# A change to a kernel

A Trainium2 kernel in raw Bass. Each change is traced through the code before it is run; then its result is given, and at the end why.

## The inputs

The reference program's inputs, by name, type and shape:

~~~text
L0_attn_hidden_states: float32 [8, 256, 256]
L0_attn_in_proj_w: float32 [4640, 256]
L0_attn_z_bias: float32 [256]
L0_attn_conv_w: float32 [4352, 4]
L0_attn_conv_b: float32 [4352]
L0_attn_D: float32 [32]
L0_attn_out_proj_w: float32 [256, 256]
L0_attn_norm1_w: float32 [256]
L0_attn_norm2_w: float32 [256]
L0_attn_gate_w: float32 [1024, 256]
L0_attn_up_w: float32 [1024, 256]
L0_attn_down_w: float32 [256, 1024]
L0_ffn_W: float32 [256, 256]
L0_ffn_gate_w: float32 [8, 256]
L0_ffn_A: float32 [8, 16, 256]
L0_ffn_B: float32 [8, 256, 16]
L1_attn_Wq: float32 [256, 256]
L1_attn_bq: float32 [256]
L1_attn_Wk: float32 [256, 256]
L1_attn_bk: float32 [256]
L1_attn_Wv: float32 [256, 256]
L1_attn_bv: float32 [256]
L1_attn_Wo: float32 [256, 256]
L1_attn_bo: float32 [256]
L1_ffn_router_w: float32 [64, 256]
L1_ffn_router_bias: float32 [64]
L1_ffn_gate_w: float32 [64, 64, 256]
L1_ffn_up_w: float32 [64, 64, 256]
L1_ffn_down_w: float32 [64, 256, 64]
L1_ffn_sh_gate_w: float32 [2, 256, 256]
L1_ffn_sh_up_w: float32 [2, 256, 256]
L1_ffn_sh_down_w: float32 [2, 256, 256]
~~~

## The kernel

This version passes the check below. Parts that the changes do not touch are left out, as marked.

~~~python
from contextlib import ExitStack
import concourse.bass as bass
from concourse import mybir
ALU = mybir.AluOpType
ACT = mybir.ActivationFunctionType
AX = mybir.AxisListType
F32 = mybir.dt.float32
BF16 = mybir.dt.bfloat16
U32 = mybir.dt.uint32
P = 128
D = 256
DC = D // P
SEQ = 256
TOKENS = 8 * SEQ
GROUP = 512
ROUNDS = TOKENS // GROUP
TILES = GROUP // P
SEQS = GROUP // SEQ
EPS = 1e-5
HEADS = 32
STATE = 64
HEADDIM = D // HEADS
TAPS = 4
PAIRS = HEADS // 2
# ... lines 25 to 27 left out
TRI = 3 * P
FF = 1024
# ... lines 30 to 33 left out
E1, TOPK, F1, CAP = 64, 4, 64, 32
SHF = 512
SLOTS = E1 * CAP
# ... lines 37 to 39 left out
EGROUPS = E1 // EG
class BankPlan:
    def __init__(self, banks, full, drained):
        self.banks, self.full_sems, self.drained_sems = banks, full, drained
        self.place, self.count = {}, [0] * len(banks)
        self.base = [0] * len(banks)
    def use(self, key, bank):
        if key in self.place:
            raise ValueError(f"{key} has its bank already")
        self.place[key] = (bank, self.count[bank])
        self.count[bank] += 1
# ... lines 51 to 54 left out
    def before(self, key, r):
        b, n = self.place[key]
        return self.drained_sems[b], self.value(b, n, r) + 1
    def full(self, key, r):
        b, n = self.place[key]
        return self.full_sems[b], self.value(b, n + 1, r)
    def drained(self, key, r):
        b, n = self.place[key]
        return self.drained_sems[b], self.value(b, n + 1, r) + 1
    def fills(self, key):
        return self.full_sems[self.place[key][0]]
    def drains(self, key):
        return self.drained_sems[self.place[key][0]]
class Signal:
    def __init__(self, sem, per):
        self.sem, self.per = sem, per
    def at(self, r, n):
        return r * self.per + n
def sandwich(nc, A, out):
    with ExitStack() as ctx:
        def sb(name, shape, dt=F32):
            return ctx.enter_context(nc.sbuf_tensor(name, shape, dt))
        def sem(name):
            return ctx.enter_context(nc.semaphore(name))
        consts_cast = sem("consts_cast")
        settled = sem("settled")
        def settle(eng):
            eng.sem_inc(settled, 1)
        def signal(name, per):
            return Signal(sem(name), per)
        banks = [ctx.enter_context(nc.psum_tensor(f"bank{i}", [P, 512], F32)) for i in range(8)]
        full = [sem(f"bank_full{i}") for i in range(8)]
# ... lines 87 to 107 stand in the diff
        chan = sb("chan", [P, DC, 8])
        kbias = sb("kbias", [P, DC, 2])
        qbias = sb("qbias", [P, DC])
# ... lines 111 to 126 left out
        cstage = h1[:, :, :].rearrange("p (a t) d -> p a (t d)", a=2)
        x1 = sb("x1", [P, TILES, D])
        tmp = sb("tmp", [P, TILES, D])
# ... lines 130 to 142 left out
        hf = sb("hf", [P, FF // P, GROUP])
        xc = sb("xc", [P, DC, GROUP])
        sz = sb("sz", [P, DC, GROUP])
        yg = sb("yg", [P, DC, GROUP])
        x_pad = sb("x_pad", [P, TILES, QUADS * P + 32])
        bc = hf[:, 0:6, :].rearrange("p (s w) l -> p s w l", s=3)
        dec = sb("dec", [P, 6, TRI])
        sc = sb("sc", [P, 4, TRI])
# ... lines 151 to 158 stand in the diff
        mx = sb("mx", [P, TILES, 8])
        ix = sb("ix", [P, TILES, 8], U32)
        ixf0 = sb("ixf0", [P, TILES, 2])
        ixf = xf[:, :, D:D + TOPK]
        row_of = sb("row_of", [P, TILES])
        own_expert = sb("own_expert", [P, EGROUPS])
# ... lines 165 to 187 left out
        before = sb("before", [P, TILES + 1, E1], BF16)
# ... lines 189 to 193 left out
        plan = BankPlan(banks, full, drained)
# ... lines 195 to 204 left out
        for c in range(DC):
            plan.use(("XT", c), 2 + c)
        uses = [(p, b, e) for p in range(PAIRS) for b in range(SEQS) for e in range(2)]
        for p in range(PAIRS):
            for w in range(2):
                if p != 1:
                    plan.use(("BC", p, w), w)
# ... lines 212 to 219 stand in the diff
            plan.use(("T", "ffn", j), 2 + j)
        for f in range(FF // P):
            plan.use(("G", f), 4 + f % 2)
            plan.use(("U", f), f % 2)
        for j in range(2):
            plan.use(("F", j), 2 + j)
# ... lines 226 to 248 left out
        for j in range(2):
            for g in range(SHF // P // 2):
                plan.use(("SG", g, j), g)
                plan.use(("SU", g, j), 2 + g)
        for j in range(2):
            plan.use(("SD", j), 4 + j)
        plan.use("pos", 6)
        for j in range(2):
# ... lines 257 to 262 stand in the diff
        consts_in = sem("consts_in")
        w_sem = {k: sem("in_" + k) for k in ("out", "ffn", "lora", "att", "moe")}
# ... lines 265 to 271 left out
        ahead_var = signal("ahead_var", 2)
        ahead_rstd = signal("ahead_rstd", 2)
        mix_ready = signal("mix_ready", 2)
        u_ready = signal("u_ready", 8)
        tap0 = signal("tap0", 34)
        dt_abs = signal("dt_abs", 1)
# ... lines 278 to 284 stand in the diff
        hw_ready = signal("hw_ready", 2)
        lora_top = signal("lora_top", 2)
        lora_exp = signal("lora_exp", 2)
        lora_added = signal("lora_added", TILES)
        lora_lg = signal("lora_lg", TILES)
        nmax_ready = signal("nmax_ready", 32)
        probs = signal("probs", 32)
        o_added = signal("o_added", 32)
        top_ready = signal("top_ready", 1)
        top_exp = signal("top_exp", 1)
        chosen_ready = signal("chosen_ready", 1)
        sidx_ready = signal("sidx_ready", 1)
# ... lines 297 to 303 stand in the diff
        EROUNDS = EGROUPS // ESLOTS
        EPAIRS = ESLOTS // 2
# ... lines 306 to 324 left out
        tail = BankPlan(banks, full, drained)
        tail.base = [ROUNDS * n + b for n, b in zip(plan.count, plan.base)]
# ... lines 327 to 345 left out
        def load_experts(sp, s, g):
            sp.dma_start(egu[s], A["w_egu"][:, :, bass.ds(g * EG, EG), :]).then_inc(e_in[s], 16)
# ... lines 348 to 471 left out
        def tail_vector(dve):
# ... lines 473 to 490 left out
            def gate(s, r):
                dve.wait_ge(e_silu.sem, e_silu.at(r, s + 1))
                dve.tensor_tensor(eh[s % 2], esg[s % 2], tail[("GU", s)][:, F1:P], ALU.mult)\
                    .then_inc(tail.drains(("GU", s)), 1)
            def results(s, r):
                dve.wait_ge(*tail.full(("YO", s), r))
                if r * 2 + s // 4 > 0:
                    dve.wait_ge(y_out[s % 4], 16 * (r * 2 + s // 4))
                dve.tensor_copy(yt[s % 4], tail[("YO", s)][:, 0:D]).then_inc(tail.drains(("YO", s)), 1)
# ... lines 500 to 509 left out
            def link(ins):
                count[0] += 1
                ins.then_inc(chain2.sem, 1)
                dve.wait_ge(chain2.sem, count[0])
            def finish(i):
                s = i % TILES
                dve.wait_ge(rstd2.sem, i + 1)
                dve.wait_ge(stored[i % 2], CREDIT + 16 * (i // 2))
# ... lines 518 to 520 left out
            for i in range(TOKENS // P):
# ... lines 522 to 532 left out
                settle(dve)
                link(dve.bn_aggr(mv[:, s, :], stats[:, s, :]))
                dve.tensor_scalar(ve[:, s:s + 1], mv[:, s, 1:2], EPS, None, ALU.add).then_inc(var2.sem, 1)
# ... lines 536 to 541 stand in the diff
        @block.sync
        def _(sp):
            for b in drained:
                sp.sem_inc(b, 1)
            for free in (stored_round, *stored):
# ... lines 547 to 555 stand in the diff
            for lo, hi, landed in zip(edges, edges[1:], w_proj):
                sp.dma_start(w_in[:, :, lo:hi], A["w_in"][:, :, lo:hi]).then_inc(landed, 16)
                if landed is w_proj[1]:
                    sp.wait_ge(w_proj[0], 16)
            sp.dma_start(w_out[:, :, :], A["w_out"]).then_inc(w_sem["out"], 16)
            sp.dma_start(w_gu[:, :, :], A["w_gu"]).then_inc(w_sem["ffn"], 16)
            sp.dma_start(w_dn[:, :, :], A["w_dn"]).then_inc(w_sem["ffn"], 16)
            sp.dma_start(w_lora[:, :, :], A["w_lora"]).then_inc(w_sem["lora"], 16)
            sp.dma_start(w_lb[:, :], A["w_lb"]).then_inc(w_sem["lora"], 16)
            sp.dma_start(w_att[:, :, :, :], A["w_att"]).then_inc(w_sem["att"], 16)
            sp.dma_start(att_rows[:, :, :], A["att_rows"].broadcast_to([P, 2, D])).then_inc(w_sem["att"], 16)
            sp.dma_start(w_rt[:, :, :], A["w_rt"]).then_inc(w_sem["moe"], 16)
            sp.dma_start(rt_bias[:, :], A["rt_bias"].broadcast_to([P, E1])).then_inc(w_sem["moe"], 16)
            sp.dma_start(w_sgu[:, :, :], A["w_sgu"]).then_inc(w_sem["moe"], 16)
            sp.dma_start(w_sdn[:, :, :], A["w_sdn"]).then_inc(w_sem["moe"], 16)
            sp.wait_ge(pads_zero, 7)
            for g in range(SLOTS // GROUP - 1):
                sp.dma_start(xg_dram[g * GROUP:(g + 1) * GROUP, :].rearrange("(t p) d -> p t d", p=P),
                             xf[:, :, :]).then_inc(zero_filled, 16)
# ... lines 575 to 580 stand in the diff
                sp.dma_start(x3_dram[tok(r), :].rearrange("(t p) d -> p t d", p=P),
                             x1[:, :, :]).then_inc(stored_round, 16)
                for j in range(2):
                    sp.wait_ge(*plan.drained(("SD", j), r))
                settle(sp)
# ... lines 586 to 596 stand in the diff
                load_experts(sp, s, s)
            store(ROUNDS - 1)
            sp.wait_ge(x_in, 16 * (ROUNDS + 1))
            tail_sync(sp)
        def transposes(pe, stage, n, src, j, r):
# ... lines 602 to 606 left out
            pe.wait_ge(*plan.before(key, r))
# ... lines 608 to 611 left out
            mm.then_inc(plan.fills(key), 1)
        def linear(pe, key, w, cols, r):
            pe.wait_ge(*plan.before(key, r))
# ... lines 615 to 617 left out
            mm.then_inc(plan.fills(key), 1)
        def first_linears(pe, stage, parts, r, turned_round):
            for j in range(2):
                pe.wait_ge(*plan.drained(("T", stage, j), turned_round))
                tokens = slice(j * HALF, (j + 1) * HALF)
                for key, w, cols in parts:
                    if j == 0:
                        pe.wait_ge(*plan.before(key, r))
                    n = cols.stop - cols.start
                    for k in range(DC):
                        mm = pe.matmul(plan[key][0:n, tokens], w[:, k, cols], uT[:, k, tokens],
                                       start=k == 0, stop=k == DC - 1)
                    if j == 1:
# ... lines 631 to 645 stand in the diff
            pe.wait_ge(w_proj[0], 16)
            with pe.Fori(0, ROUNDS) as r:
                x_cols = [slice(D + c * P, D + (c + 1) * P) for c in range(DC)]
                first_linears(pe, "mix", [("dt", w_in, slice(2 * D, 2 * D + HEADS)), (("X", 0), w_in, x_cols[0])],
# ... lines 650 to 657 left out
                pe.wait_ge(cum_ready.sem, cum_ready.at(r, 1))
                pe.wait_ge(*plan.before("cumT", r))
# ... lines 660 to 663 left out
                mm.then_inc(plan.fills("cumT"), 1)
# ... lines 665 to 668 left out
                for c in range(DC):
                    pe.wait_ge(*plan.drained(("X", c), r))
                    pe.wait_ge(*plan.before(("XT", c), r))
                    for t in range(TILES):
# ... lines 673 to 688 stand in the diff
                    rows = slice(e * STATE, (e + 1) * STATE)
                    B, C = bc[rows, p % 3, 0, :], bc[rows, p % 3, 1, :]
                    o = b * SEQ
                    pe.matmul(plan[key][:, 0:SEQ], B[:, o:o + P], C[:, o:o + SEQ], start=True, stop=True)
                    return key, lambda: pe.matmul(plan[key][:, SEQ:TRI], B[:, o + P:o + SEQ],
                                                  C[:, o + P:o + SEQ], start=True, stop=True)
                def add_y(ns):
                    for n in ns:
                        pe.wait_ge(*plan.drained(("CB", *uses[n]), r))
                    for i in range(2):
                        for n in ns:
# ... lines 700 to 704 left out
                            if i == 0:
                                pe.matmul(y[:, o:o + SEQ], x_block(2 * b, q, hq), s[:, 0:SEQ],
                                          start=False, stop=False, skip_group_check=True)
                            else:
                                pe.matmul(y[:, o + P:o + SEQ], x_block(2 * b + 1, q, hq),
                                          s[:, SEQ:TRI], start=False, stop=True,
                                          skip_group_check=True).then_inc(y_added.sem, 1)
# ... lines 712 to 719 stand in the diff
                    for n in ns:
                        pe.wait_ge(*plan.before(("CB", *uses[n]), r))
                    for key, second in [products(n) for n in ns]:
                        second().then_inc(plan.fills(key), 1)
                    if p + 2 < PAIRS:
# ... lines 725 to 727 left out
                    if g == 1:
                        for c in range(DC):
                            pe.wait_ge(*plan.before(("Y", c), r))
                            pe.matmul(plan[("Y", c)][:, :], zeros_bf[:, 0:P], zeros_bf[:, :], start=True,
                                      stop=False, skip_group_check=True).then_inc(plan.fills(("Y", c)), 1)
# ... lines 733 to 736 left out
                for j in range(2):
                    pe.wait_ge(*plan.before(("O", j), r))
                for c in range(DC):
                    pe.wait_ge(yg_ready.sem, yg_ready.at(r, c + 1))
                    for j in range(2):
# ... lines 742 to 746 left out
                        if c == DC - 1:
                            mm.then_inc(plan.fills(("O", j)), 1)
# ... lines 749 to 758 left out
                for j in range(2):
                    pe.wait_ge(*plan.before(("F", j), r))
# ... lines 761 to 893 left out
                def shared_hidden(j):
                    for g in range(SHF // P // 2):
                        for name, o in (("SG", 2 * g * P), ("SU", SHF + 2 * g * P)):
                            key = (name, g, j)
                            pe.wait_ge(*plan.before(key, r))
# ... lines 899 to 904 left out
                            mm.then_inc(plan.fills(key), 1)
                def shared_down(j):
                    for g in range(SHF // P // 2):
                        pe.wait_ge(*plan.drained(("SU", g, j), r))
                    pe.wait_ge(*plan.before(("SD", j), r))
# ... lines 910 to 914 left out
                    mm.then_inc(plan.fills(("SD", j)), 1)
# ... lines 916 to 921 left out
                pe.wait_ge(*plan.before("pos", r))
                for t in range(TILES):
                    pe.matmul(plan["pos"][:, t * E1:(t + 1) * E1], earlier[:, :], chosen[:, t, :],
                              start=True, stop=False)
                    mm = pe.matmul(plan["pos"][:, t * E1:(t + 1) * E1], ones_bf[:, :], before[:, t, :],
                                   start=False, stop=True)
                mm.then_inc(plan.fills("pos"), 1)
                shared_down(1)
                for j in range(2):
                    transposes(pe, "mix", 0, u, j, r)
# ... lines 932 to 938 stand in the diff
                cols = slice(j * HALF, (j + 1) * HALF)
                if scale is None:
# ... lines 941 to 946 left out
                ins.then_inc(plan.drains(key), 1)
# ... lines 948 to 950 left out
            with act.Fori(0, ROUNDS) as r:
                def first_tap(key, dst, j):
                    act.wait_ge(*plan.full(key, r))
                    act.activation(dst, plan[key][:, :], ACT.Identity, bias=conv_b[:, j:j + 1],
                                   scale=conv_w[:, j, TAPS - 1:TAPS]).then_inc(tap0.sem, 1)
                act.wait_ge(*plan.full("dt", r))
                act.activation(sp_a[:, :], plan["dt"][0:HEADS, :], ACT.Abs).then_inc(dt_abs.sem, 1)
                act.wait_ge(dt_abs.sem, dt_abs.at(r, 1))
                act.activation(sp_b[:, :], sp_a[:, :], ACT.Exp, scale=-1.0).then_inc(exp_dt.sem, 1)
                act.wait_ge(exp_dt.sem, exp_dt.at(r, 1))
                act.activation(sp_a[:, :], sp_b[:, :], ACT.Ln, bias=1.0).then_inc(dt_log.sem, 1)
# ... lines 962 to 965 left out
                act.wait_ge(*plan.full("cumT", r))
                act.activation(cum_tok[:, :, :], plan["cumT"][:, 0:TILES * HEADS]
                               .rearrange("p (t h) -> p t h", t=TILES), ACT.Copy)\
                                   .then_inc(plan.drains("cumT"), 1)
                for c in range(DC):
                    key = ("Z", c)
                    act.wait_ge(*plan.full(key, r))
                    act.activation(sz[:, c, :], plan[key][:, :], ACT.Silu, bias=chan[:, c, 0:1])\
                        .then_inc(plan.drains(key), 1)
# ... lines 975 to 977 left out
                for c in range(DC):
                    act.wait_ge(*plan.full(("XT", c), r))
# ... lines 980 to 984 left out
                    ins.then_inc(plan.drains(("XT", c)), 1)
                act.wait_ge(*plan.drained("cumT", r))
                for p in range(PAIRS):
                    for i in range(4):
# ... lines 989 to 1006 stand in the diff
                        act.wait_ge(*plan.drained(("O", t // 2), r))
                    act.activation(tmp[:, t, :], h1[:, t, :], ACT.Square, scale=1.0 / 16,
# ... lines 1009 to 1011 left out
                def silu_gate(gk, uk, f):
                    act.wait_ge(*plan.full((gk, f), r))
                    if f >= 2:
                        act.wait_ge(*plan.drained((uk, f - 2), r))
                    act.activation(sg[:, f % 2, :], plan[(gk, f)][:, :], ACT.Silu)\
                        .then_inc(plan.drains((gk, f)), 1)
                for f in range(FF // P):
                    silu_gate("G", "U", f)
                for j in range(2):
                    turned("lora", j, r)
                    if j == 1:
                        act.wait_ge(lora_top.sem, lora_top.at(r, 1))
                        act.activation(wk[:, H[0], 0:2], wk[:, H[0], 0:2], ACT.Exp).then_inc(lora_exp.sem, 1)
                    for t in (2 * j, 2 * j + 1):
                        act.wait_ge(*plan.full(("L", t), r))
                        act.activation(lg0[:, t, :], plan[("L", t)][:, D:D + EXPERTS0], ACT.Copy)\
                            .then_inc(lora_lg.sem, 1)
                for j in range(2):
                    if j == 1:
                        act.wait_ge(lora_top.sem, lora_top.at(r, 2))
                        act.activation(wk[:, H[1], 0:2], wk[:, H[1], 0:2], ACT.Exp).then_inc(lora_exp.sem, 1)
                    act.wait_ge(*plan.full(("LT", j), r))
                    act.activation(hwT[:, j * HALF:(j + 1) * HALF], plan[("LT", j)][:, 0:HALF],
                                   ACT.Copy).then_inc(plan.drains(("LT", j)), 1)
                for j in range(2):
                    turned("att", j, r)
                for c in range(DC):
                    act.wait_ge(*plan.full(("Q", c), r))
                    act.activation(qT[:, c, :], plan[("Q", c)][:, :], ACT.Identity,
                                   bias=qbias[:, c:c + 1], scale=0.25).then_inc(plan.drains(("Q", c)), 1)
                    act.wait_ge(*plan.full(("K", c), r))
                    act.activation(kT[0][:, c, :], plan[("K", c)][:, :], ACT.Identity,
                                   bias=kbias[:, c, 0:1], scale=parity[:, 0:1])
                    act.activation(kT[1][:, c, :], plan[("K", c)][:, :], ACT.Identity,
                                   bias=kbias[:, c, 1:2], scale=parity[:, 1:2])\
                                       .then_inc(plan.drains(("K", c)), 1)
# ... lines 1048 to 1052 left out
                for n in range(32 + 4):
                    if n < 32:
# ... lines 1055 to 1057 left out
                        for i, cols in enumerate((slice(0, P), slice(P, TRI))):
                            ins = act.activation(pr[:, n % 6, cols], plan[("S", n)][:, cols], ACT.Exp,
                                                 bias=nmax[:, n % 4, i:i + 1], accum_out=esum[:, n % 4, i:i + 1])
# ... lines 1061 to 1073 left out
                def shared_silu(j):
                    for g in range(SHF // P // 2):
                        act.wait_ge(*plan.full(("SG", g, j), r))
                        if j == 1:
                            act.wait_ge(*plan.drained(("SU", g, 0), r))
                        act.activation(sg[:, g, :], plan[("SG", g, j)][:, :], ACT.Silu)\
                            .then_inc(plan.drains(("SG", g, j)), 1)
                def shared_sum(j):
                    act.wait_ge(*plan.full(("SD", j), r))
                    act.activation(tmp[:, H[j], :], plan[("SD", j)][:, :]
                                   .rearrange("p (t d) -> p t d", t=2), ACT.Copy)\
                                       .then_inc(plan.drains(("SD", j)), 1)
# ... lines 1086 to 1093 left out
                act.activation(wk[:, :, :], lk[:, :, :], ACT.Exp).then_inc(top_exp.sem, 1)
# ... lines 1095 to 1098 left out
        def _(pool):
# ... lines 1100 to 1109 left out
            pool.memset(tmp[:, :, :], 0.0).then_inc(pads_zero, 1)
            pool.memset(x_pad[:, :, :], 0.0).then_inc(pads_zero, 1)
            pool.memset(v_pad[:, :, :, :, :], 0.0).then_inc(pads_zero, 1)
            pool.memset(before[:, :, :], 0.0).then_inc(pads_zero, 1)
            pool.memset(xf[:, :, 0:D], 0.0).then_inc(pads_zero, 1)
            pool.memset(xf[:, :, D:XROW], -1.0).then_inc(pads_zero, 1)
            pool.wait_ge(pads_zero, 7)
# ... lines 1117 to 1129 stand in the diff
                        out=xg_dram, out_offset=bass.IndirectOffsetOnAxis(ap=sidx[:, i:i + 1], axis=0),
                        in_=xf[:, i // TOPK, :], in_offset=None, bounds_check=SLOTS - 1,
                        oob_is_err=False).then_inc(scattered, 16)
            tail_pool(pool)
        @block.vector
        def _(dve):
# ... lines 1136 to 1168 left out
            ahead_second_variance(0)
            for j in range(2):
# ... lines 1171 to 1185 stand in the diff
                dve.tensor_scalar(qbias[:, c:c + 1], chan[:, c, 4:5], 0.25, None, ALU.mult)
            dve.memset(stats[:, 0, 0:1], 0.0).then_inc(consts_cast, 1)
            dve.wait_ge(consts_cast, 1)
            dve.wait_ge(pads_zero, 7)
            with dve.Fori(0, ROUNDS) as r:
                count = [0]
                def link(ins):
                    count[0] += 1
                    ins.then_inc(chain.sem, 1)
                    dve.wait_ge(chain.sem, chain.at(r, count[0]))
# ... lines 1196 to 1236 left out
                def tap(s, chunks):
                    for n, (key, dst, j) in enumerate(chunks):
# ... lines 1239 to 1241 left out
                        else:
                            dve.wait_ge(chain.sem, chain.at(r, last_tap[0]))
                    for n, (key, dst, j) in enumerate(chunks):
# ... lines 1245 to 1248 left out
                        if s < TAPS - 1:
                            ins.then_inc(chain.sem, 1)
                            count[0] += 1
                            last_tap[0] = count[0]
                        else:
                            ins.then_inc(plan.drains(key), 1)
# ... lines 1255 to 1257 left out
                dve.wait_ge(*plan.full("dt", r))
                dt = plan["dt"][0:HEADS, :]
                dve.wait_ge(dt_log.sem, dt_log.at(r, 1))
                dve.scalar_tensor_tensor(sp_b[:, :], dt, 0.0, sp_a[:, :], ALU.max, ALU.add)\
                    .then_inc(plan.drains("dt"), 1)
                dve.wait_ge(*plan.drained("dt", r))
                for b in range(SEQS):
                    ins = dve.tensor_tensor_scan(cumP[:, b * SEQ:(b + 1) * SEQ], ones[0:HEADS, :],
# ... lines 1266 to 1281 stand in the diff
                    tap(s, [bc_chunk(0, w) for w in range(2)])
                for s in range(1, TAPS - 1):
                    tap(s, [bc_chunk(1, w) for w in range(2)])
                def output(c):
                    dve.wait_ge(y_added.sem, y_added.at(r, 32 * (c + 1)))
                    dve.scalar_tensor_tensor(yg[:, c, :], xc[:, c, :], chan[:, c, 1:2], plan[("Y", c)][:, :],
                                             ALU.mult, ALU.add).then_inc(plan.drains(("Y", c)), 1)
                    dve.wait_ge(*plan.drained(("Y", c), r))
                    dve.tensor_tensor(yg[:, c, :], yg[:, c, :], sz[:, c, :], ALU.mult).then_inc(yg_ready.sem, 1)
                for n in range(4 * PAIRS):
                    if n == 2 * PAIRS + 6:
# ... lines 1293 to 1299 stand in the diff
                    dve.tensor_tensor(sc[:, n % 4, :], dec[:, n % 4, :], plan[key][:, 0:TRI],
                                      ALU.mult).then_inc(plan.drains(key), 1)
                    if n == 1:
                        tap(TAPS - 1, [bc_chunk(1, w) for w in range(2)])
                    if e == 1 and n >= 2 and uses[n - 2][0] + 2 < PAIRS:
# ... lines 1305 to 1311 left out
                for j in range(2):
                    dve.wait_ge(*plan.full(("O", j), r))
                    dve.tensor_tensor(half_of(h1, j), plan[("O", j)][:, :], half_of(hn, j), ALU.add)\
                        .then_inc(plan.drains(("O", j)), 1)
# ... lines 1316 to 1321 left out
                def gate(gk, uk, f):
                    dve.wait_ge(*plan.drained((gk, f), r))
                    dve.wait_ge(*plan.full((uk, f), r))
                    dve.tensor_tensor(hf[:, f, :], sg[:, f % 2, :], plan[(uk, f)][:, :], ALU.mult)\
                        .then_inc(plan.drains((uk, f)), 1)
                for f in range(FF // P):
                    gate("G", "U", f)
                for j in range(2):
                    dve.wait_ge(*plan.full(("F", j), r))
                    dve.tensor_tensor(half_of(h1, j), plan[("F", j)][:, :], half_of(h1, j), ALU.add)\
                        .then_inc(plan.drains(("F", j)), 1)
# ... lines 1333 to 1338 left out
                    norm(tiles(x1, H[j]), u, H[j]).then_inc(u_ready.sem, 1)
# ... lines 1340 to 1376 left out
                for j in range(2):
# ... lines 1378 to 1380 left out
                    for t in (2 * j, 2 * j + 1):
                        dve.scalar_tensor_tensor(x1[:, t, :], plan[("L", t)][:, 0:D], rs[:, t:t + 1], x1[:, t, :],
                                                 ALU.mult, ALU.add).then_inc(plan.drains(("L", t)), 1)
# ... lines 1384 to 1386 left out
                    norm(tiles(x1, H[j]), u, H[j]).then_inc(u_ready.sem, 1)
# ... lines 1388 to 1390 left out
                for j in range(2):
                    dve.wait_ge(*plan.full(("V", j), r))
# ... lines 1393 to 1397 left out
                    ins.then_inc(plan.drains(("V", j)), 1)
                def attended(j):
                    dve.wait_ge(*plan.full(("W", j), r))
                    dve.tensor_tensor(h1[:, H[j], :],
                                      plan[("W", j)][:, :].rearrange("p (t d) -> p t d", t=2),
                                      att_rows[:, 1, :].unsqueeze(1).broadcast_to([P, 2, D]),
                                      ALU.add).then_inc(plan.drains(("W", j)), 1)
# ... lines 1405 to 1408 left out
                def attended_norm(j):
                    answered()
                    link(add_scaled(j, tiles(h1, H[j]), x1))
                def routed_moments(j):
                    keep_shift(j)
                    moments(tiles(x1, H[j]), H[j])
                    ask(mv[:, H[j], 1], H[j])
# ... lines 1416 to 1422 stand in the diff
                    if n == 2:
                        ahead_stats(r + 1)
# ... lines 1425 to 1444 left out
                    if n < 32:
                        dve.wait_ge(*plan.full(("S", n), r))
# ... lines 1447 to 1463 left out
                def shared_gate(j, g):
                    dve.wait_ge(*plan.drained(("SG", g, j), r))
                    dve.wait_ge(*plan.full(("SU", g, j), r))
# ... lines 1467 to 1509 left out
          .unsqueeze(2).broadcast_to([P, TILES, TOPK, E1]), ALU.mult).then_inc(plan.drains("pos"), 1)
# ... lines 1511 to 1523 left out
                dve.tensor_tensor(lk[:, :, :], lk[:, :, :],
                                  wsum[:, :].unsqueeze(2).broadcast_to([P, TILES, TOPK]),
                                  ALU.subtract).then_inc(top_ready.sem, 1)
# ... lines 1527 to 1535 left out
def _layouts(np, i):
# ... lines 1537 to 1545 left out
    low = np.where(q >= k, 0.0, -1e30).astype(f)
# ... lines 1547 to 1550 left out
    pairs = 512 + state.reshape(16, 1, 128) + 2048 * np.arange(2)[None, :, None]
    proj_rows = np.concatenate([np.arange(512), np.arange(4608, 4640), pairs.ravel()])
    gu = np.concatenate([i["L1_ffn_gate_w"], i["L1_ffn_up_w"]], 1)
    a = {
        "x": np.ascontiguousarray(i["L0_attn_hidden_states"].reshape(-1, 256)),
# ... lines 1556 to 1567 stand in the diff
        "conv_b": np.ascontiguousarray(i["L0_attn_conv_b"][conv_rows].reshape(34, 128).T),
        "w_in": chunks(i["L0_attn_in_proj_w"][proj_rows].T),
        "w_out": chunks(i["L0_attn_out_proj_w"].T),
        "w_gu": chunks(np.concatenate([i["L0_attn_gate_w"], i["L0_attn_up_w"]], 0).T),
# ... lines 1572 to 1599 left out
~~~

## The check

Each version is built for the chip and then run in the instruction-level simulator with its race detector on. The run must end, and the outputs must be finite and agree with the reference within bounds. A version can fail by a data race, a semaphore race, a deadlock, NaN or inf, wrong values, a read of memory that it has not written, or a refusal by the build. The simulator fills memory that was never written with NaN and refuses most reads of bytes that still belong to an earlier tile.

## Change 1, to the kernel above

~~~diff
--- before.py
+++ after.py
@@ -87,21 +87,19 @@
         drained = [sem(f"bank_drained{i}") for i in range(8)]
         xg_dram = nc.dram_tensor("xg_dram", (SLOTS, XROW), F32, kind="Internal").ap()
         y_dram = nc.dram_tensor("y_dram", (TOKENS * TOPK, D), F32, kind="Internal").ap()
+        cum_dram = nc.dram_tensor("cum_dram", (HEADS, GROUP), F32, kind="Internal").ap()
         x3_dram = nc.dram_tensor("x3_dram", (TOKENS, D), F32, kind="Internal").ap()
         sh_dram = nc.dram_tensor("sh_dram", (TOKENS, D), F32, kind="Internal").ap()
         ident = sb("ident", [P, P])
         ident_bf = sb("ident_bf", [P, P], BF16)
-        keyq_mask = sb("keyq_mask", [P, 2 * P], BF16)
         qkey_mask = sb("qkey_mask", [P, 2 * P], BF16)
         earlier = sb("earlier", [P, P], BF16)
         ones_bf = sb("ones_bf", [P, P], BF16)
         zeros_bf = sb("zeros_bf", [P, 512], BF16)
-        neg_sel = sb("neg_sel", [96, HEADS], BF16)
         ones = sb("ones", [P, SEQ])
         iota = sb("iota", [P, E1])
         half = sb("half", [P, TILES])
         parity = sb("parity", [P, 2])
-        neg_in = sb("neg_in", [96, HEADS])
         w_in = sb("w_in", [P, DC, PROJ])
         conv_w = sb("conv_w", [P, 34, TAPS])
         conv_b = sb("conv_b", [P, 34])
@@ -151,8 +149,13 @@
         sp_a = hf[0:HEADS, 6, :]
         sp_b = hf[0:HEADS, 7, :]
         cumP = hf[0:HEADS, 5, :]
-        mid0 = sb("mid0", [HEADS, GROUP], BF16)
-        cum3 = sb("cum3", [96, SEQS, TRI], BF16)
+        spare_row = sb("spare_row", [P, 2 * SEQ])
+        rows_of = [x1[:, 2 * i:2 * i + 2, :].rearrange("p t d -> p (t d)") for i in range(2)] \
+            + [tmp[:, 2 * i:2 * i + 2, :].rearrange("p t d -> p (t d)") for i in range(2)] \
+            + [hf[:, 6, :], hf[:, 7, :], spare_row[:, :],
+               dec[:, 4:6, :].rearrange("p n l -> p (n l)")[:, 0:2 * SEQ]]
+        crow = [x.rearrange("p (e l) -> p e l", e=2) for x in rows_of]
+        CROWS = len(crow)
         cum_tok = sb("cum_tok", [P, TILES, HEADS])
         sg = xc
         lg0 = sb("lg0", [P, TILES, EXPERTS0])
@@ -212,8 +215,7 @@
         for p in range(PAIRS):
             for b in range(SEQS):
                 for e in range(2):
-                    plan.use(("A", p, b, e), 2 + e)
-                    plan.use(("CB", p, b, e), 4 + e)
+                    plan.use(("CB", p, b, e), 2 + 2 * b + e)
         for j in range(2):
             plan.use(("O", j), j)
         for j in range(2):
@@ -257,6 +259,7 @@
             plan.use(("T", "mix", j), j)
             plan.base[j] = 1
         CREDIT = 16
+        ZERO_FILL = 16 * (SLOTS // GROUP - 1 + TOKENS * TOPK // GROUP)
         ALL = slice(0, TILES)
         H = [slice(0, 2), slice(2, 4)]
         POWERS = [H[0], H[1]] + 3 * [H[0], H[0], H[1], H[1]]
@@ -278,7 +281,10 @@
         dt_log = signal("dt_log", 1)
         exp_dt = signal("exp_dt", 1)
         cum_ready = signal("cum_ready", 1)
-        cum3_ready = signal("cum3_ready", 1)
+        cum_out = sem("cum_out")
+        crow_in = [sem(f"crow_in{i}") for i in range(CROWS)]
+        decayed = signal("decayed", 64)
+        masked = signal("masked", 64)
         y_added = signal("y_added", 64)
         yg_ready = signal("yg_ready", DC)
         sumsq = signal("sumsq", TILES)
@@ -297,7 +303,7 @@
         scattered = sem("scattered")
         stored_round = sem("stored_round")
         zero_filled = sem("zero_filled")
-        chain = signal("dve_chain", 178)
+        chain = signal("dve_chain", 173)
         x3_ready = signal("x3_ready", 2)
         ahead_chain = signal("ahead_chain", 7)
         ESLOTS = 8
@@ -536,6 +542,8 @@
                 if i >= 1:
                     finish(i - 1)
             finish(TOKENS // P - 1)
+        def head_of(p, e):
+            return 4 * (2 * (p // 4) + e) + p % 4
         block = ctx.enter_context(nc.Block())
         def tok(r, n=GROUP, o=0):
             return bass.ds(r * GROUP + o, n)
@@ -547,9 +555,9 @@
                 sp.sem_inc(free, CREDIT)
             sp.dma_start(xin[:, :, :], A["x"][0:GROUP, :].rearrange("(t p) d -> p t d", p=P)).then_inc(x_in, 16)
             for dst, name in ((ident[:, :], "ident"), (iota[:, :], "iota"), (parity[:, :], "parity"),
-                              (cstage[:, 0, 0:2 * P], "keyq_mask"), (cstage[:, 1, 0:2 * P], "qkey_mask"),
+                              (cstage[:, 1, 0:2 * P], "qkey_mask"),
                               (cstage[:, 0, TRI:512], "earlier"),
-                              (neg_in[:, :], "neg_sel"), (row_of[:, :], "row_of"), (own_expert[:, :], "own_expert"),
+                              (row_of[:, :], "row_of"), (own_expert[:, :], "own_expert"),
                               (chan[:, :, :], "chan"), (conv_w[:, :, :], "conv_w"), (conv_b[:, :], "conv_b")):
                 sp.dma_start(dst, A[name]).then_inc(consts_in, 16)
             edges = [0] + [2 * D + HEADS + 2 * P * n for n in (*PROJ_PAIRS, PAIRS)]
@@ -575,6 +583,20 @@
             for g in range(TOKENS * TOPK // GROUP):
                 sp.dma_start(y_dram[g * GROUP:(g + 1) * GROUP, :].rearrange("(p t) d -> p (t d)", p=P),
                              tmp[:, :, :].rearrange("p t d -> p (t d)")).then_inc(zero_filled, 16)
+            def broadcast_rows(r):
+                sp.wait_ge(cum_ready.sem, cum_ready.at(r, 1))
+                settle(sp)
+                sp.dma_start(cum_dram[:, :], cumP[:, :]).then_inc(cum_out, 16)
+                sp.wait_ge(stored_round, r * 32 + CREDIT)
+                sp.wait_ge(zero_filled, ZERO_FILL)
+                sp.wait_ge(cum_out, r * 16 + 16)
+                for g in range(2 * PAIRS):
+                    p, b = divmod(g, SEQS)
+                    h = head_of(p, 0)
+                    if g >= CROWS:
+                        sp.wait_ge(decayed.sem, decayed.at(r, 2 * (g - CROWS) + 2))
+                    sp.dma_start(crow[g % CROWS], cum_dram[h:h + 5:4, b * SEQ:(b + 1) * SEQ].unsqueeze(0)
+                                 .broadcast_to([P, 2, SEQ])).then_inc(crow_in[g % CROWS], 16)
             def store(r):
                 sp.wait_ge(x3_ready.sem, x3_ready.at(r, 2))
                 settle(sp)
@@ -586,11 +608,13 @@
                 sp.dma_start(sh_dram[tok(r), :].rearrange("(t p) d -> p t d", p=P),
                              tmp[:, :, :]).then_inc(stored_round, 16)
             with sp.Fori(0, ROUNDS - 1) as r:
+                broadcast_rows(r)
                 sp.wait_ge(x_free.sem, x_free.at(r, 2))
                 settle(sp)
                 sp.dma_start(xin[:, :, :], A["x"][bass.ds(r * GROUP + GROUP, GROUP), :]
                              .rearrange("(t p) d -> p t d", p=P)).then_inc(x_in, 16)
                 store(r)
+            broadcast_rows(ROUNDS - 1)
             sp.wait_ge(x_free.sem, x_free.at(ROUNDS - 1, 2))
             sp.dma_start(xin[:, :, :], A["x"][0:GROUP, :].rearrange("(t p) d -> p t d", p=P)).then_inc(x_in, 16)
             for s in range(ESLOTS):
@@ -631,15 +655,13 @@
                         mm.then_inc(plan.fills(key), 1)
         def on_diagonal(bank):
             return bank[:, :].rearrange("p (b n) -> p b n", n=P)[:, 0:3:2, :]
-        def head_of(p, e):
-            return 4 * (2 * (p // 4) + e) + p % 4
         def x_block(t, q, hq):
             return x_pad[:, t, q * P + 32 * hq:q * P + 32 * (hq + 1)]
         def head_rows(h):
             return slice(32 * (h // 2 % 4), 32 * (h // 2 % 4) + 32)
         @block.tensor
         def _(pe):
-            pe.wait_ge(consts_in, 192)
+            pe.wait_ge(consts_in, 160)
             for j in range(2):
                 transposes(pe, "mix", 0, u, j, -1)
             pe.wait_ge(consts_cast, 1)
@@ -673,16 +695,6 @@
                         mm = pe.transpose(plan[("XT", c)][:, t * P:(t + 1) * P],
                                           xc[:, c, t * P:(t + 1) * P], ident[:, :])
                     mm.then_inc(plan.fills(("XT", c)), 1)
-                pe.wait_ge(cum3_ready.sem, cum3_ready.at(r, 1))
-                def decays(n):
-                    p, b, e = uses[n]
-                    key = ("A", p, b, e)
-                    pe.wait_ge(*plan.before(key, r))
-                    h = head_of(p, e)
-                    pe.matmul(plan[key][:, 0:TRI], neg_sel[:, h:h + 1].broadcast_to([96, P]),
-                              cum3[:, b, :], start=True, stop=False)
-                    pe.matmul(on_diagonal(plan[key]), ident_bf[:, :], keyq_mask[:, :], start=False,
-                              stop=True).then_inc(plan.fills(key), 1)
                 def products(n):
                     p, b, e = uses[n]
                     key = ("CB", p, b, e)
@@ -712,8 +724,6 @@
                 for g in range(2 * PAIRS):
                     p, b = divmod(g, SEQS)
                     ns = (2 * g, 2 * g + 1)
-                    for n in ns:
-                        decays(n)
                     if b == 0:
                         for w in range(2):
                             pe.wait_ge(*plan.drained(("BC", p, w), r))
@@ -932,7 +942,7 @@
             tail_tensor(pe)
         @block.scalar
         def _(act):
-            act.wait_ge(consts_in, 192)
+            act.wait_ge(consts_in, 160)
             def turned(stage, j, r, scale=None):
                 key = ("T", stage, j)
                 act.wait_ge(*plan.full(key, r))
@@ -989,18 +999,19 @@
                         n = 4 * p + i
                         _, b, e = uses[n]
                         h = head_of(p, e)
-                        key = ("A", p, b, e)
-                        act.wait_ge(*plan.full(key, r))
+                        g = 2 * p + b
+                        if e == 0:
+                            act.wait_ge(crow_in[g % CROWS], (r * (2 * PAIRS // CROWS) + g // CROWS) * 16 + 16)
                         if n >= 4:
                             act.wait_ge(*plan.drained(("CB", *uses[n - 4]), r))
-                        act.activation(dec[:, n % 4, 0:SEQ], plan[key][:, 0:SEQ], ACT.Exp,
-                                       bias=cum_tok[:, 2 * b, h:h + 1])
-                        act.activation(dec[:, n % 4, SEQ:TRI], plan[key][:, SEQ:TRI], ACT.Exp,
-                                       bias=cum_tok[:, 2 * b + 1, h:h + 1]).then_inc(plan.drains(key), 1)
+                        act.activation(dec[:, n % 4, 0:SEQ], crow[g % CROWS][:, e, :], ACT.Exp,
+                                       bias=cum_tok[:, 2 * b, h:h + 1], scale=-1.0)
+                        act.activation(dec[:, n % 4, SEQ:TRI], crow[g % CROWS][:, e, P:SEQ], ACT.Exp,
+                                       bias=cum_tok[:, 2 * b + 1, h:h + 1], scale=-1.0).then_inc(decayed.sem, 1)
                         if e == 1 and p + 2 < PAIRS:
                             first_tap(("BC", p + 2, b), bc[:, (p + 2) % 3, b, :], 2 + 16 * b + p + 2)
                 act.wait_ge(stored_round, r * 32 + CREDIT)
-                for zeroed, n in ((zero_filled, 16 * (SLOTS // GROUP - 1 + TOKENS * TOPK // GROUP)), (scattered, CREDIT)):
+                for zeroed, n in ((zero_filled, ZERO_FILL), (scattered, CREDIT)):
                     act.wait_ge(zeroed, n)
                 for t in range(TILES):
                     if t % 2 == 0:
@@ -1117,13 +1128,19 @@
             pool.dma_start(xg_dram[SLOTS - GROUP:SLOTS, :].rearrange("(t p) d -> p t d", p=P),
                            xf[:, :, :]).then_inc(scattered, CREDIT)
             with pool.Fori(0, ROUNDS) as r:
+                for n in range(4 * PAIRS):
+                    pool.wait_ge(decayed.sem, decayed.at(r, n + 1))
+                    settle(pool)
+                    diagonal = dec[:, n % 4, :].rearrange("p (b l) -> p b l", l=P)[:, 0:3:2, :]
+                    pool.affine_select(diagonal, diagonal, pattern=[[0, 2], [1, P]], base=0, channel_multiplier=-1,
+                                       compare_op=ALU.is_ge, fill=0.0).then_inc(masked.sem, 1)
                 for n, cols in enumerate(POWERS):
                     if n == len(POWERS) - 4:
                         ahead_powers(r + 1)
                     power(n + 1, cols, r)
                 pool.wait_ge(sidx_ready.sem, sidx_ready.at(r, 1))
                 settle(pool)
-                pool.wait_ge(zero_filled, 16 * (SLOTS // GROUP - 1 + TOKENS * TOPK // GROUP))
+                pool.wait_ge(zero_filled, ZERO_FILL)
                 pool.wait_ge(scattered, CREDIT)
                 for i in range(TILES * TOPK):
                     pool.indirect_dma_start(
@@ -1171,15 +1188,13 @@
                 ahead_layernorm(0, j)
             for j in range(2):
                 ahead_rmsnorm(0, j)
-            dve.wait_ge(consts_in, 192)
+            dve.wait_ge(consts_in, 160)
             dve.tensor_copy(ident_bf[:, :], ident[:, :])
-            dve.tensor_copy(keyq_mask[:, :], cstage[:, 0, 0:2 * P])
             dve.tensor_copy(qkey_mask[:, :], cstage[:, 1, 0:2 * P])
             dve.tensor_copy(earlier[:, :], cstage[:, 0, TRI:512])
             dve.memset(ones_bf[:, :], 1.0)
             dve.memset(zeros_bf[:, :], 0.0)
             dve.memset(ones[:, :], 1.0)
-            dve.tensor_copy(neg_sel[:, :], neg_in[:, :])
             for c in range(DC):
                 for e in range(2):
                     dve.tensor_tensor(kbias[:, c, e:e + 1], chan[:, c, 5:6], parity[:, e:e + 1], ALU.mult)
@@ -1266,16 +1281,6 @@
                                                  sp_b[:, b * SEQ:(b + 1) * SEQ], 0.0, ALU.mult, ALU.add)
                 ins.then_inc(cum_ready.sem, 1)
                 dve.wait_ge(cum_ready.sem, cum_ready.at(r, 1))
-                by_seq = cumP[:, :].rearrange("p (b l) -> p b l", b=SEQS)
-                rest = sp_a[:, :].rearrange("p (b l) -> p b l", b=SEQS)
-                mid = mid0[:, :].rearrange("p (b l) -> p b l", b=SEQS)
-                link(dve.tensor_copy(cum3[0:HEADS, :, 0:SEQ], by_seq))
-                link(dve.tensor_tensor(rest, by_seq, cum3[0:HEADS, :, 0:SEQ], ALU.subtract))
-                link(dve.tensor_copy(mid, rest))
-                dve.tensor_copy(cum3[HEADS:2 * HEADS, :, 0:SEQ], mid)
-                link(dve.tensor_tensor(rest, rest, mid, ALU.subtract))
-                link(dve.tensor_copy(cum3[2 * HEADS:96, :, 0:SEQ], rest))
-                dve.tensor_copy(cum3[:, :, SEQ:TRI], cum3[:, :, P:SEQ]).then_inc(cum3_ready.sem, 1)
                 for s in range(1, TAPS):
                     tap(s, [(("X", c), xc[:, c, :], c) for c in range(DC)])
                 for s in range(1, TAPS):
@@ -1293,7 +1298,7 @@
                         output(0)
                     p, b, e = uses[n]
                     key = ("CB", p, b, e)
-                    dve.wait_ge(*plan.drained(("A", p, b, e), r))
+                    dve.wait_ge(masked.sem, masked.at(r, n + 1))
                     dve.wait_ge(*plan.full(key, r))
                     if n >= 4:
                         dve.wait_ge(y_added.sem, y_added.at(r, n - 3))
@@ -1416,7 +1421,7 @@
                 def routed_norm(j):
                     answered()
                     if j == 0:
-                        dve.wait_ge(zero_filled, 16 * (SLOTS // GROUP - 1 + TOKENS * TOPK // GROUP))
+                        dve.wait_ge(zero_filled, ZERO_FILL)
                         dve.wait_ge(scattered, r * (TILES * TOPK * 16) + CREDIT)
                     normed(tiles(x1, H[j]), xf, H[j]).then_inc(u_ready.sem, 1)
                 for n in range(32 + 1):
@@ -1556,12 +1561,10 @@
         "ident": np.eye(128, dtype=f),
         "iota": np.tile(np.arange(64, dtype=f), (128, 1)),
         "parity": np.stack([(np.arange(128) % 32 < 16), (np.arange(128) % 32 >= 16)], 1).astype(f),
-        "keyq_mask": np.concatenate([low, low], 1),
         "qkey_mask": np.concatenate([low.T, low.T], 1),
         "row_of": (4.0 * (np.arange(4)[None, :] * 128 + np.arange(128)[:, None])).astype(f),
         "own_expert": (4.0 * np.arange(16)[None, :] + np.arange(128)[:, None] // 32).astype(f),
         "earlier": (k < q).astype(f),
-        "neg_sel": -np.tile(np.eye(32, dtype=f), (3, 1)),
         "chan": channels(i["L0_attn_z_bias"], np.repeat(i["L0_attn_D"], 8), i["L0_attn_norm1_w"],
                          i["L0_attn_norm2_w"], i["L1_attn_bq"], i["L1_attn_bk"]),
         "conv_w": np.ascontiguousarray(i["L0_attn_conv_w"][conv_rows].reshape(34, 128, 4).transpose(1, 0, 2)),
~~~

### Trace

1. The diff, in order.
 - Buffers: `cum_dram` added; `keyq_mask`, `neg_sel`, `neg_in`, `mid0`, `cum3` dropped; `spare_row` and eight `crow` views over x1, tmp, hf 6 and 7, spare_row and dec 4:6 added.
 - PSUM: the "A" uses go; CB moves from banks 4+e to 2+2b+e.
 - Semaphores: `cum3_ready` out; `cum_out`, eight `crow_in`, `decayed`, `masked` in; chain 178 to 173.
 - `ZERO_FILL` is named; `head_of` moves up; two constant DMAs go, 192 to 160.
 - SP gains `broadcast_rows`; PE loses `decays`; ACT reads crow with `scale=-1.0`; Pool gains 64 `affine_select`; DVE loses the cum3 split and waits on `masked`.

2. Counts. The constant list had 12 DMAs; 10 remain, 160. The printed waits on PE, ACT and DVE all say 160. The removed DVE block held five `link` calls, and 178 - 5 = 173. ZERO_FILL is 16*(3+16) = 304, the old expression. Per partition, 512+64+128+1024+1536 = 3264 bytes go and 2048 come, so space shrinks.

3. Row geometry. `head_of(p, 1)` is `head_of(p, 0) + 4`, so `h:h+5:4` picks both heads; the largest h is 27, ending at 32 of 32 rows. `unsqueeze(0).broadcast_to([P, 2, SEQ])` matches a crow of 2x256. A source may repeat elements; the Trainium skill's DMA page forbids repeats only in a destination. dec 4:6 flattens to 768 and the first 512 are used; ACT's slots n%4 stay in 0..3.

4. Crow reuse. n = 4p+2b+e, so g = n//2. Trip g=0: no reuse wait, crow_in[0] reaches 16 in round 0, and ACT waits (0+0)*16+16. Trip g=8: SP waits decayed 2, meaning n=0 and n=1 are read, and ACT then waits 32. Trip g=31: SP waits decayed 48, and ACT waits 64. Round 1, g=0: ACT waits 80, four fills later. Could two DMAs share a crow_in in flight? Within a round, a refill needs `decayed`, which ACT posts only after waiting on the earlier fill; the first eight of the next round follow ACT's last crow_in waits through `dt_log` and `cum_ready`. It closes.

5. Overwritten bytes. Are x1 and tmp still being stored? `sp.wait_ge(stored_round, r * 32 + CREDIT)` counts both stores of round r-1. tmp also feeds the zero fills: `sp.wait_ge(zero_filled, ZERO_FILL)`. Readers of x1, hf and dec in the previous round on DVE and ACT stand before `dt_log` and `cum_ready`, on which SP waits. PE's reads of hf 6 and 7 in the FFN end before F is full, and DVE waits on that.

6. hf 6 and 7 are `sp_a` and `sp_b`. The printed readers are the softplus and the scan, and the last scan raises `cum_ready`. A PE read of `sp_b` in lines 660 to 668 would be unordered with g=5, but those lines are left out and the printed drain of cumT takes only the TILES*HEADS cum columns. No fault can be rested on it.

7. cumP is hf 5, which is also bc slot 2, w=1. ACT first writes it in `first_tap(("BC", 2, 1))` at n=3. By then ACT has waited on crow_in[1], whose DMA SP issued after `sp.wait_ge(cum_out, r * 16 + 16)`; cumT is drained too. The read of cumP is finished. Rewriting `cum_dram` next round follows the last crow_in waits on ACT, through dt_log and cum_ready.

8. Waits lost with `decays`. ACT's wait for A full also showed that PE had passed the preceding products. Does ACT now overwrite a bc slot still read? At n=4p+1 it writes slot (p+2)%3, w=0, last used by pair p-1; the CB drained waits reach only n=4p-3, while products 4p-2 and 4p-1 read B as well. What remains is `act.wait_ge(*plan.full(key, r))` for BC p+2. Its matmul belongs to the `if p + 2 < PAIRS` block of pair p, after group 2p-1 in PE order, and matmuls complete in program order. The order survives.

9. dec slots. ACT writes n after CB n-4 is drained. Pool waits `decayed.at(r, n + 1)`, masks in place and posts `masked`; DVE waits `masked.at(r, n + 1)`. One increment follows the second activation, and ScalarE is strict FIFO. The value read by DVE is always the masked one.

10. PSUM. Each of banks 2 to 5 gets 16 CB uses; XT precedes them in banks 2 and 3, both in plan order and in PE order. `before` makes n wait for n-4, the previous use of its bank. BC for pair 1 drains only after DVE n=1; had it stood in banks 2 to 5 the old kernel would have locked at n=0, since A and CB filled those banks there. So moving CB meets no late drain.

11. Deadlock. Pool masks before POWERS; its earlier rounds need only ACT and DVE work from those rounds, and SP's zero fills. DVE at n=4p+1 needs decayed 4p+1, which ACT posts before its BC wait. SP now loads the next x after its row fills; the fills need ACT, Pool, DVE and PE inside the same scan loop, none of which needs the next x there. `store(r-1)` precedes `broadcast_rows(r)` on SP. No cycle is found.

12. Mask direction. The select keeps elements where -partition + l >= 0, that is q >= k, matching `low`. The three blocks of 128 are taken at 0 and 2, the diagonal ones. GpSimd touches SBUF only, and each core keeps to its own partitions.

13. Overflow. The old -1e30 came before Exp; now unmasked q<k entries reach exp(cum_k - cum_q), a sum of up to 127 softplus values. With values near 0.7 that is about 89, beside the fp32 limit of 88.7, so inf may stand briefly in dec. Does it spread? `affine_select` replaces it with `fill=0.0` rather than multiplying, and DVE multiplies only after `masked`. It harms only if the check rejects an inf in an intermediate; input scales are not printed.

14. Weighing. No certain fault follows from the printed lines. The riskiest new access is the crow fill over aliased live buffers, closed by the `cum_ready`, `stored_round`, `zero_filled` and `decayed` waits. The remaining doubts are the transient overflow first, then unprinted readers of `sp_b`. The version is expected to pass.

Verdict before the run: it passes the check (chance of passing: 66 in 100).

### Result

The version produced NaN or inf.

~~~text
NonfiniteError: dt.float32@x1_set:[[1024, 128], [1, 256]]_acted has 652 nonfinite elements, 1.98974609375%
~~~

## Trying a fix

Step 13 found this: the 128 by 256 input with row 1024 is an x1-backed `crow` half, acted on by the first Exp. Its 652 nonfinite results are 1.98974609375% of 32768. The masks must precede Exp; the overlapping row slices need separate masked copies, hence `dec`.

~~~diff
--- before.py
+++ after.py
@@ -1000,12 +1000,10 @@
                         _, b, e = uses[n]
                         h = head_of(p, e)
-                        g = 2 * p + b
-                        if e == 0:
-                            act.wait_ge(crow_in[g % CROWS], (r * (2 * PAIRS // CROWS) + g // CROWS) * 16 + 16)
+                        act.wait_ge(masked.sem, masked.at(r, n + 1))
                         if n >= 4:
                             act.wait_ge(*plan.drained(("CB", *uses[n - 4]), r))
-                        act.activation(dec[:, n % 4, 0:SEQ], crow[g % CROWS][:, e, :], ACT.Exp,
+                        act.activation(dec[:, n % 4, 0:SEQ], dec[:, n % 4, 0:SEQ], ACT.Exp,
                                        bias=cum_tok[:, 2 * b, h:h + 1], scale=-1.0)
-                        act.activation(dec[:, n % 4, SEQ:TRI], crow[g % CROWS][:, e, P:SEQ], ACT.Exp,
+                        act.activation(dec[:, n % 4, SEQ:TRI], dec[:, n % 4, SEQ:TRI], ACT.Exp,
                                        bias=cum_tok[:, 2 * b + 1, h:h + 1], scale=-1.0).then_inc(decayed.sem, 1)
                         if e == 1 and p + 2 < PAIRS:
@@ -1130,9 +1128,14 @@
             with pool.Fori(0, ROUNDS) as r:
                 for n in range(4 * PAIRS):
-                    pool.wait_ge(decayed.sem, decayed.at(r, n + 1))
+                    g, e = divmod(n, 2)
+                    if e == 0:
+                        pool.wait_ge(crow_in[g % CROWS], (r * (2 * PAIRS // CROWS) + g // CROWS) * 16 + 16)
+                    if n >= 4:
+                        pool.wait_ge(*plan.drained(("CB", *uses[n - 4]), r))
                     settle(pool)
-                    diagonal = dec[:, n % 4, :].rearrange("p (b l) -> p b l", l=P)[:, 0:3:2, :]
-                    pool.affine_select(diagonal, diagonal, pattern=[[0, 2], [1, P]], base=0, channel_multiplier=-1,
-                                       compare_op=ALU.is_ge, fill=0.0).then_inc(masked.sem, 1)
+                    pool.affine_select(dec[:, n % 4, 0:SEQ], crow[g % CROWS][:, e, :], pattern=[[1, SEQ]], base=0,
+                                       channel_multiplier=-1, compare_op=ALU.is_ge, fill=1e30)
+                    pool.affine_select(dec[:, n % 4, SEQ:TRI], crow[g % CROWS][:, e, P:SEQ], pattern=[[1, P]], base=0,
+                                       channel_multiplier=-1, compare_op=ALU.is_ge, fill=1e30).then_inc(masked.sem, 1)
                 for n, cols in enumerate(POWERS):
                     if n == len(POWERS) - 4:
@@ -1299,5 +1302,5 @@
                     p, b, e = uses[n]
                     key = ("CB", p, b, e)
-                    dve.wait_ge(masked.sem, masked.at(r, n + 1))
+                    dve.wait_ge(decayed.sem, decayed.at(r, n + 1))
                     dve.wait_ge(*plan.full(key, r))
                     if n >= 4:
~~~

Both diagonal blocks hold 1e30 before `scale=-1.0`, so Exp gives zero there, and elsewhere its argument is not positive. Pool waits for the row and the free `dec` slot; `masked`, `decayed` and the CB drains then order Pool, ACT and DVE. Signal counts and space stay. The risks are unprinted readers of `dec` or `sp_b`, whose race the overflow could have hidden. Chance of passing: 70 in 100.

The patched version passed the check.

The run confirms that filling with 1e30 before Exp removes the overflow; the patched version was not run on a chip. By the code the outputs are the same without the patch: it keeps the inf from arising in the intermediate and so quiets the check, but the outputs had no fault for it to mend. The diagonal blocks hold 1e30 only where q<k, not throughout; elsewhere they keep the row's values. "The masks must precede Exp" is too strong: bounding the exponent at zero would also do. The selects now cover 384 columns instead of 256, and each waits for a free `dec` slot. SP's refill could wait on `masked` instead of `decayed`. No race over `sp_b` was reported.

## Why change 1 failed

The deciding rule shows in the message: the run rejects an inf in an activation's own result, even where a later select overwrites it. Before the change, `keyq_mask` put -1e30 where q<k into PSUM, accumulated by the matmul in `decays` ahead of Exp, so the exponent was bounded.

On a chip the infs lie only where q<k in the diagonal block that the select overwrites, so by the code only the checker objects; not run.

The trace in hindsight. Step 13 found the mechanism and then dismissed it: "It harms only if the check rejects an inf in an intermediate; input scales are not printed." The check lists "NaN or inf" as a failure without limiting it to outputs, and the result shows that it covers intermediates. The argument that `fill=0.0` replaces the inf concerns only what reaches the output.

Its size estimate leaned low. Steps of 0.7 over 127 positions put only the farthest pair at the limit; the message implies many pairs beyond it. The removed matmul with `keyq_mask` showed in the diff that the exponent used to be bounded. Step 12 checked the mask's direction and not its place relative to Exp. Apart from the failure, the count in step 11 is one short: at n=4p+1 `masked.at(r, n + 1)` needs `decayed` at 4p+2, which ACT also posts before its BC wait, so no deadlock follows.

Step 14 ranked the overflow first among the doubts, yet named the `crow` aliasing as the riskiest access and expected a pass. The patched version keeps that aliasing and passes, so no second fault showed.

To carry over. When a change moves a mask from before an Exp to after it, bound the unmasked exponent against fp32's limit near 88.7, and treat an inf in the Exp's own output as a failure if the check covers intermediates, even where a later select overwrites it.
